# The block_b pipeline of the mixer: the recurrence step, its copy-back, and the staging of the second layer norm's statistics across TensorE, ScalarE and VectorE

A Trainium2 kernel in raw Bass, reviewed for correctness before it was run.

## The reference

~~~python
import numpy as np
import jax
import jax.numpy as jnp
def _softmax(x, axis=-1):
    return jax.nn.softmax(x, axis=axis)
def _gelu(x):
    return jax.nn.gelu(x, approximate=True)
def _silu(x):
    return jax.nn.silu(x)
def _sigmoid(x):
    return jax.nn.sigmoid(x)
def _layernorm(x, axis=-1, eps=1e-05):
    m = jnp.mean(x, axis=axis, keepdims=True)
    v = jnp.var(x, axis=axis, keepdims=True)
    return (x - m) / jnp.sqrt(v + eps)
def _scatter_add(tgt, idx, src, axis=0):
    return tgt.at[idx].add(src)
def _segment_sum(src, seg, n):
    return jax.ops.segment_sum(src, seg, n)
kernel_name = 'mk_seq_preln_d1_jaxref_r4_2e23f5'
def setup_inputs(seed: int=0):
    np.random.seed(seed)
    _w = jnp.asarray
    def _L0_attn_setup():
        import jax, jax.numpy as jnp
        import numpy as np
        B, T, D_MODEL, D_STATE = (8, 512, 256, 64)
        key = jax.random.key(seed)
        ks = jax.random.split(key, 10)
        def lecun(k, shape):
            fan_in = shape[0]
            return jax.random.normal(k, shape, dtype=jnp.float32) / jnp.sqrt(jnp.float32(fan_in))
        return {'x': jax.random.normal(ks[0], (B, T, D_MODEL), dtype=jnp.float32), 'W_in': lecun(ks[1], (D_MODEL, D_STATE)), 'b_in': jnp.zeros((D_STATE,), dtype=jnp.float32), 'W_gate': lecun(ks[2], (D_MODEL, D_MODEL)), 'b_gate': jnp.zeros((D_MODEL,), dtype=jnp.float32), 'W_out': lecun(ks[3], (D_MODEL, D_MODEL)), 'b_out': jnp.zeros((D_MODEL,), dtype=jnp.float32), 'A': lecun(ks[4], (D_STATE, D_STATE)) * 0.1, 'Bm': lecun(ks[5], (D_STATE, D_STATE)), 'C': lecun(ks[6], (D_MODEL, D_STATE)), 'D': lecun(ks[7], (D_MODEL, D_STATE))}
    _L0_attn_in = _L0_attn_setup()
    def _L0_ffn_setup():
        import jax, jax.numpy as jnp
        import numpy as np
        B, T, D, E = (4, 256, 256, 8)
        HD = 4 * D
        key = jax.random.key(seed)
        k1, k2, k3, k4 = jax.random.split(key, 4)
        std = 0.5 * D ** (-0.5)
        bound = 3.0 ** 0.5 * std
        x = jax.random.normal(k1, (B, T, D), dtype=jnp.float32)
        router_w = jax.random.normal(k2, (E, D), dtype=jnp.float32) * 0.02
        expert_fc = jax.random.uniform(k3, (E, D, HD), dtype=jnp.float32, minval=-bound, maxval=bound)
        expert_proj = jax.random.normal(k4, (E, D, HD), dtype=jnp.float32) * 0.02
        return {'x': x, 'router_w': router_w, 'expert_fc': expert_fc, 'expert_proj': expert_proj}
    _L0_ffn_in = _L0_ffn_setup()
    _d = {'L0_attn_x': _L0_attn_in['x'], 'L0_attn_W_in': _L0_attn_in['W_in'], 'L0_attn_b_in': _L0_attn_in['b_in'], 'L0_attn_W_gate': _L0_attn_in['W_gate'], 'L0_attn_b_gate': _L0_attn_in['b_gate'], 'L0_attn_W_out': _L0_attn_in['W_out'], 'L0_attn_b_out': _L0_attn_in['b_out'], 'L0_attn_A': _L0_attn_in['A'], 'L0_attn_Bm': _L0_attn_in['Bm'], 'L0_attn_C': _L0_attn_in['C'], 'L0_attn_D': _L0_attn_in['D'], 'L0_ffn_router_w': _L0_ffn_in['router_w'], 'L0_ffn_expert_fc': _L0_ffn_in['expert_fc'], 'L0_ffn_expert_proj': _L0_ffn_in['expert_proj']}
    _x0 = _d['L0_attn_x']
    _d['L0_attn_x'] = jax.random.normal(jax.random.fold_in(jax.random.key(seed), 1), (2, 2048, 256), dtype=_x0.dtype)
    del _x0
    return _d
def reference(L0_attn_x, L0_attn_W_in, L0_attn_b_in, L0_attn_W_gate, L0_attn_b_gate, L0_attn_W_out, L0_attn_b_out, L0_attn_A, L0_attn_Bm, L0_attn_C, L0_attn_D, L0_ffn_router_w, L0_ffn_expert_fc, L0_ffn_expert_proj):
    def _L0_attn_ref(x, W_in, b_in, W_gate, b_gate, W_out, b_out, A, Bm, C, D):
        import jax, jax.numpy as jnp
        import numpy as np
        B, T, D_MODEL, D_STATE = (8, 512, 256, 64)
        u = x @ W_in + b_in
        gate = jax.nn.sigmoid(x @ W_gate + b_gate)
        u_t_first = jnp.swapaxes(u, 0, 1)
        h0 = jnp.zeros((x.shape[0], A.shape[0]), dtype=x.dtype)
        def step(h, u_t):
            h = h @ A + u_t @ Bm
            return (h, h)
        _, hs = jax.lax.scan(step, h0, u_t_first)
        hs = jnp.swapaxes(hs, 0, 1)
        y = jnp.einsum('btn,dn->btd', hs, C) + jnp.einsum('btn,dn->btd', u, D)
        y = y * gate
        return y @ W_out + b_out
    def _L0_ffn_ref(x, router_w, expert_fc, expert_proj):
        import jax, jax.numpy as jnp
        import numpy as np
        B, T, D, E = (4, 256, 256, 8)
        HD = 4 * D
        logits = jnp.einsum('btd,ed->bte', x, router_w)
        probs = jax.nn.softmax(logits, axis=-1)
        expert_ids = jnp.argmax(probs, axis=-1)
        mask = jax.nn.one_hot(expert_ids, E, dtype=x.dtype)
        h = jnp.einsum('btd,edh->ebth', x, expert_fc)
        h = jnp.square(jax.nn.relu(h))
        out_e = jnp.einsum('ebth,edh->ebtd', h, expert_proj)
        output = jnp.einsum('ebtd,bte->btd', out_e, mask)
        return output
    x = L0_attn_x
    x = x + _L0_attn_ref(_layernorm(x, axis=-1), L0_attn_W_in, L0_attn_b_in, L0_attn_W_gate, L0_attn_b_gate, L0_attn_W_out, L0_attn_b_out, L0_attn_A, L0_attn_Bm, L0_attn_C, L0_attn_D)
    x = x + _L0_ffn_ref(_layernorm(x, axis=-1), L0_ffn_router_w, L0_ffn_expert_fc, L0_ffn_expert_proj)
    return x
_drawn_inputs = setup_inputs
def setup_inputs(seed=0):
    import zlib
    import numpy as np
    out = dict(_drawn_inputs(seed))
    spreads = {'L0_attn_b_in': (0.0, 0.1), 'L0_attn_b_gate': (0.0, 0.324), 'L0_attn_b_out': (0.0, 0.1)}
    factors = {}
    for name, (base, spread) in spreads.items():
        noise = np.random.default_rng([zlib.crc32(name.encode()), seed]).standard_normal(out[name].shape)
        drawn = base * np.exp(spread * noise) if base else spread * noise
        out[name] = jnp.asarray(drawn.astype(out[name].dtype))
    for name, factor in factors.items():
        out[name] = (out[name] * factor).astype(out[name].dtype)
    return out
~~~

## The kernel before

This version passed the check below.

Parts that the change does not touch are left out, as marked.

~~~python
from contextlib import ExitStack
import concourse.bass as bass
from concourse import mybir
ALU = mybir.AluOpType
ACT = mybir.ActivationFunctionType
F32 = mybir.dt.float32
F32R = mybir.dt.float32r
I32 = mybir.dt.int32
U32 = mybir.dt.uint32
AX_X = mybir.AxisListType.X
P = 128
def ssm_moe_kernel(nc, x, w_mix, w_gate, w_out, w_out_t, b_out, bias_cols, a_mat, ab, ab_t, cd_t, fc, proj, out):
    NB, T, D = x.shape
    S = a_mat.shape[0]
    NE = fc.shape[0]
    HD = fc.shape[3]
    KC = D // P
    HC = HD // P
    NJ = P
    L = T // NJ
    NR = NB * L
    NTOK = NB * T
    BC = NB * NJ
    CM, CS = D + NE, D + NE + 1
    ROW = D + NE + 2
    TT = 2 * P
    NT = NTOK // TT + NE - 1
    NSLOT = 2 * (NT + 2)
    WC = KC * HD + HC * D
    EPS = 1e-5
    assert NB == 2 and KC == 2 and S == 64 and L == 16 and HC == 8 and NE == 8 and BC == TT
    x_rows = x.rearrange("b (j i) d -> j b i d", i=L)
    scratch = nc.dram_tensor("x1_rows", (NTOK + 1, ROW), F32, kind="Internal").ap()
    scratch_rows = scratch[0:NTOK, :].rearrange("(b j i) w -> j b i w", b=NB, i=L)
    with ExitStack() as ctx:
        def sem(name):
            return ctx.enter_context(nc.semaphore(name))
        def allocator(stack):
            def sb(name, shape, dt=F32):
                return stack.enter_context(nc.sbuf_tensor(name, shape, dt))
# ... lines 41 to 106 left out
        ycat = sb("ycat", [P, D])
        step_w = sb("step_w", [P, S])
        powers = sb("powers", [S, L + 1, S])
        pow_t = sb("pow_t", [S, 4, S])
# ... lines 111 to 122 left out
        sums_t = sb("sums_t", [P, NB, S])
        carry = sb("carry", [S, 2, NB, NJ])
        stats2 = sb("stats2", [P, 2, NB, 6])
        mv2 = sb("mv2", [P, 2, NB, 2])
        std2 = sb("std2", [P, 2, NB])
        mixer.close()
        sb = allocator(ctx)
# ... lines 130 to 136 left out
        bank01 = ctx.enter_context(nc.psum_tensor("bank01", [P, 2, 512], F32))
        bank = [bank01[:, 0, :], bank01[:, 1, :]]
        bank += [ctx.enter_context(nc.psum_tensor(f"bank{n}", [P, 512], F32)) for n in range(2, 6)]
        bank67 = ctx.enter_context(nc.psum_tensor("bank67", [P, 2, 512], F32))
# ... lines 141 to 143 left out
        s_wl = sem("s_wl")
        s_rawf = sem("s_rawf")
        s_rawp = sem("s_rawp")
        s_const = sem("s_const")
        s_split = sem("s_split")
        s_pmm = sem("s_pmm")
        s_pcp = sem("s_pcp")
        s_yc = sem("s_yc")
        s_ycs = sem("s_ycs")
        s_bm = sem("s_bm")
        s_hu = sem("s_hu")
        s_rx = sem("s_rx")
        s_rp = sem("s_rp")
        s_bn0 = sem("s_bn0")
        s_stat = sem("s_stat")
        s_std = sem("s_std")
        s_xn = sem("s_xn")
        s_xt = sem("s_xt")
        s_xth = sem("s_xth")
        s_xtl = sem("s_xtl")
        s_u = sem("s_u")
        s_us = sem("s_us")
        s_g = sem("s_g")
        s_gs = sem("s_gs")
        s_e = sem("s_e")
        s_ecp = sem("s_ecp")
        s_cmm = sem("s_cmm")
        s_ccp = sem("s_ccp")
        s_bias = sem("s_bias")
        s_h = sem("s_h")
        s_hs0 = sem("s_hs0")
        s_hs1 = sem("s_hs1")
        s_y = sem("s_y")
        s_yg = sem("s_yg")
        s_o = sem("s_o")
        s_x1 = sem("s_x1")
        s_bn = sem("s_bn")
        s_mv = sem("s_mv")
        s_nm = sem("s_nm")
        s_std2 = sem("s_std2")
        s_rc = sem("s_rc")
        s_st = sem("s_st")
        s_rt = sem("s_rt")
        s_exp = sem("s_exp")
        s_cnt = sem("s_cnt")
        s_hot = sem("s_hot")
        s_slot = sem("s_slot")
        s_ids = sem("s_ids")
        s_wsh = sem("s_wsh")
        s_wsp = sem("s_wsp")
        s_wsd = sem("s_wsd")
        s_idc = sem("s_idc")
        s_odc = sem("s_odc")
        s_in = sem("s_in")
        s_xe = sem("s_xe")
        s_xet = sem("s_xet")
        s_xeh = sem("s_xeh")
        s_xel = sem("s_xel")
        s_fc = sem("s_fc")
        s_relu = sem("s_relu")
        s_sqh = sem("s_sqh")
        s_sqs = sem("s_sqs")
# ... lines 206 to 211 left out
        QI = L // 4
        EXP_COUNT = 5
        R_COUNT = 18
        ROUTER = rows[:, :, :, :].rearrange("p b i w -> p i b w")[:, :, :, D:D + NE]
        NEG_MEAN2 = rows[:, :, :, :].rearrange("p b i w -> p i b w")[:, :, :, CM]
        RSTD2 = rows[:, :, :, :].rearrange("p b i w -> p i b w")[:, :, :, CS]
        def by_block(v):
            return v.rearrange("p (i b) e -> p i b e", b=NB)
# ... lines 220 to 223 left out
        NWL = 16 * 5
        HALF = WC // 2
# ... lines 226 to 230 left out
        def _(sp):
            sp.dma_start(ab_t_s[:], ab_t).then_inc(s_ab, 16)
            sp.dma_start(powers[:, L - 1, :], a_mat).then_inc(s_ab, 16)
            def load_x(q):
                for b in range(NB):
                    sp.dma_start(rows[:, b, q * QI:(q + 1) * QI, 0:D],
                                 x_rows[:, b, q * QI:(q + 1) * QI, :]).then_inc(s_x[q], 16)
            load_x(0)
# ... lines 239 to 244 left out
            sp.dma_start(cd_t_s[:], cd_t).then_inc(s_wl, 16)
            sp.dma_start(step_w[:], ab).then_inc(s_wl, 16)
            sp.dma_start(w_ext[:, :, 0:D], w_out.rearrange("(k p) s -> p k s", p=P)).then_inc(s_wl, 16)
            sp.dma_start(w_out_t_s[:], w_out_t.rearrange("(k p) s -> p k s", p=P)).then_inc(s_wl, 16)
# ... lines 249 to 251 left out
            for q in range(4):
                sp.wait_ge(s_nm, (q + 1) * QI)
                sp.wait_ge(s_rc, (q + 1) * QI)
                sp.dma_start(scratch_rows[:, :, q * QI:(q + 1) * QI, :],
                             rows[:, :, q * QI:(q + 1) * QI, :]).then_inc(s_st, 16)
            with sp.Fori(0, NE - 1) as e:
                sp.wait_ge(s_wsd, e + 1)
# ... lines 259 to 264 left out
        def _(pool):
# ... lines 266 to 283 left out
            pool.wait_ge(s_wa, 3 * 16)
            pool.tensor_scalar(w_mix_h[:], w_mix_s[:], 1.0, 0.0, ALU.mult, ALU.add).then_inc(s_split, 1)
            pool.tensor_scalar(w_gate_h[:], w_gate_s[:], 1.0, 0.0, ALU.mult, ALU.add).then_inc(s_split, 1)
            pool.wait_ge(s_split, 2)
            pool.tensor_tensor(w_mix_l[:], w_mix_s[:], w_mix_h[:].bitcast(F32), ALU.subtract).then_inc(s_split, 1)
            pool.tensor_tensor(w_gate_l[:], w_gate_s[:], w_gate_h[:].bitcast(F32), ALU.subtract).then_inc(s_split, 1)
            pool.wait_ge(s_wl, NWL)
            def high_weights(par, nth):
                for n, loaded in enumerate((s_rawf, s_rawp)):
                    wait_apart(pool, (loaded, (nth + 1) * 16))
                    c = slice(n * HALF, (n + 1) * HALF)
                    pool.tensor_scalar(wh[par][:, c], wraw[:, c], 1.0, 0.0, ALU.mult, ALU.add).then_inc(s_wsh, 1)
            def low_weights(par, nth):
                pool.wait_ge(s_wsh, (nth + 1) * 2)
# ... lines 298 to 308 left out
            pool.tensor_tensor(by_block(router_term[:]), all_e(neg_mean[:]), all_rows(sums_r[:, 0, :]),
                               ALU.mult).then_inc(s_rp, 1)
            pool.tensor_tensor(ROUTER, ROUTER, all_e(std[:]), ALU.mult).then_inc(s_rp, 1)
            pool.wait_ge(s_rp, 2)
            pool.tensor_tensor(ROUTER, ROUTER, by_block(router_term[:]), ALU.subtract).then_inc(s_rp, 1)
# ... lines 314 to 368 left out
        def _(act):
            def copies(n, pairs):
                act.wait_ge(s_pmm, n)
                for dst, src in pairs:
                    last = act.copy(dst, src)
                last.then_inc(s_pcp, 1)
            for n, m in enumerate((1, 2, 4, 8)):
                new = bank[5][0:S, 0:m * S]
                pairs = [(powers[:, L - 2 * m:L - m, :].rearrange("p k s -> p (k s)"), new),
# ... lines 378 to 381 left out
            def std1(half):
                h = slice(half * L // 2, (half + 1) * L // 2)
                act.wait_ge(s_stat, 7 * half + 6)
                act.activation(std[:, h, :], var[:, h, :], ACT.Sqrt, bias=eps_s[:, 0:1]).then_inc(s_std, 1)
            act.wait_ge(s_const, 5)
            std1(0)
            copies(5, [(chunk_w[S:2 * S, n * 8:(n + 1) * 8, :].rearrange("p k s -> p (k s)"),
                        bank67[S:2 * S, n, :]) for n in range(2)])
            act.wait_ge(s_wa, 3 * 16)
            def carry_powers(n):
# ... lines 392 to 401 left out
            def high1(i, par, free):
                act.wait_ge(s_xt, i + 1)
                if free:
                    act.wait_ge(s_g, i - 1)
                act.copy(xt_h[:, par, :, :].rearrange("p k c -> p (k c)"), bank[par][:, :]).then_inc(s_xth, 1)
            def block_a(i, par, free, more=True):
                act.wait_ge(s_u, i + 1)
                if free:
                    act.wait_ge(s_e, i - 1)
                    act.wait_ge(s_hu, i - 1)
                act.activation(mix[:, par, :], bank[2][:, 0:BC], ACT.Identity, bias=bias_s[:, 0:1]).then_inc(s_us, 1)
                if more:
                    high1(i + 1, 1 - par, free or par == 1)
                act.wait_ge(s_g, i + 1)
                for m in range(KC):
                    last = act.activation(gate[:, m, bass.ds(i, 1), :].rearrange("p o c -> p (o c)"),
                                          bank[3 + par][:, m * BC:(m + 1) * BC], ACT.Sigmoid,
                                          bias=bias_s[:, 1 + m:2 + m])
                last.then_inc(s_gs, 1)
            high1(0, 0, False)
            for i in range(8):
                block_a(i, i % 2, i >= 2)
                if i < 6:
                    carry_powers(i)
                if i == 5:
                    std1(1)
            with act.Fori(4, L // 2 - 1) as q:
                for par in range(2):
                    block_a(q * 2 + par, par, True)
            block_a(L - 2, 0, True)
            block_a(L - 1, 1, True, more=False)
            act.wait_ge(s_e, L)
            act.copy(ROUTER, bank[5][:, 0:NR * NE].rearrange("p (i b e) -> p i b e", b=NB, e=NE)).then_inc(s_rx, 1)
            act.wait_ge(s_yc, 1)
            act.copy(w_ext[:, :, D:D + NE], bank[3][:, D:D + KC * NE].rearrange("p (m e) -> p m e", e=NE))
            act.copy(sums_r[:], bank[3][:, D + KC * NE:D + (KC + 2) * NE].rearrange("p (n e) -> p n e", e=NE))
            act.copy(ycat[:], bank[3][:, 0:D]).then_inc(s_ycs, 1)
            def block_b(i, par, upto=4 * L):
                if upto == 4 * L or upto < L - 1:
                    act.wait_ge(s_h, i + 1)
                    act.copy(hu[0:S, bass.ds(i + 1, 1), 0:NJ].rearrange("p o c -> p (o c)"),
                             bank[2][0:S, 0:NJ]).then_inc(s_hs0, 1)
                if upto == 4 * L or 1 <= upto < L + 1:
                    act.wait_ge(s_mv, i)
                    if upto >= 3:
                        act.wait_ge(s_rc, i - 2)
                    act.activation(std2[:, 1 - par, :], mv2[:, 1 - par, :, 1], ACT.Sqrt,
                                   bias=eps_s[:, 0:1]).then_inc(s_std2, 1)
            for i in range(4):
                block_b(i, i % 2, i)
            with act.Fori(2, L // 2 - 1) as q:
                for par in range(2):
                    block_b(q * 2 + par, par)
            for i in range(L - 2, L + 1):
                block_b(i, i % 2, i)
            act.wait_ge(s_rt, EXP_COUNT)
            act.activation(prob[:], prob[:], ACT.Exp).then_inc(s_exp, 1)
            def high_x(t):
                act.wait_ge(s_xet, t + 1)
                act.copy(xe_h[:].rearrange("p k c -> p (k c)"), bank[4][:, :]).then_inc(s_xeh, 1)
            act.wait_ge(s_ids, 1)
            high_x(0)
            with act.Fori(0, NE) as e:
                first = act.value_load(bounds[0:1, bass.ds(e, 1)], min_val=0, max_val=NT - 1)
                end = act.value_load(bounds[0:1, bass.ds(e + 1, 1)], min_val=1, max_val=NT)
                with act.Fori(first, end) as t:
                    def square(c):
                        act.wait_ge(s_relu, t * HC + (c + 1))
                        act.activation(hid_h[:, c, :], relu_s[:, c % 4, :], ACT.Square).then_inc(s_sqh, 1)
                    for c in range(HC):
                        act.wait_ge(s_fc, t * HC + (c + 1))
                        if c >= 4:
                            act.wait_ge(s_sqs, t * HC + (c - 3))
                        else:
                            act.wait_ge(s_xel, t + 1)
                        act.activation(relu_s[:, c % 4, :], bank[c % 4][:, 0:TT], ACT.Relu).then_inc(s_relu, 1)
                        if c >= 1:
                            square(c - 1)
                    square(HC - 1)
                    high_x(t + 1)
        @block.tensor
        def _(pe):
            def three_pass(dst, lhs, rhs, start, stop):
                pe.matmul(dst, lhs[1], rhs[0], start=start, stop=False)
                pe.matmul(dst, lhs[0], rhs[1], start=False, stop=False)
                return pe.matmul(dst, lhs[0], rhs[0], start=False, stop=stop)
            def one(dst, lhs, rhs):
                return pe.matmul(dst, lhs, rhs, start=True, stop=True)
            pe.wait_ge(s_ab, 32)
            tr = ab_t_s[0:S, 0:S]
            for n, m in enumerate((1, 2, 4, 8)):
                if n:
                    pe.wait_ge(s_pcp, n)
                one(bank[5][0:S, 0:m * S], tr, powers[:, L - m:L, :].rearrange("p k s -> p (k s)"))
                one(bank[2][0:S, 0:S], powers[:, L - m, :], tr).then_inc(s_pmm, 1)
                tr = pow_t[:, n, :]
            pe.wait_ge(s_pcp, 4)
            pe.wait_ge(s_const, 4)
            for n in range(2):
                last = one(bank67[:, n, :], ab_t_s[0:S, :],
                           powers[:, 1 + 8 * n:9 + 8 * n, :].rearrange("p k s -> p (k s)"))
            last.then_inc(s_pmm, 1)
            def carry_powers(n):
# ... lines 505 to 509 left out
                if n % 2 == 0:
                    one(bank[2][0:S, 0:S], tr, carry_w[:, 3 * r, :])
                    last = one(bank[2][0:S, 2 * S:3 * S], carry_w[:, 3 * r, :], tr)
                else:
                    last = one(bank[2][0:S, 0:2 * S], t2,
                               carry_w[:, 3 * r:3 * r + 2, :].rearrange("p k s -> p (k s)"))
                    if r < 2:
                        last = one(bank[2][0:S, 2 * S:3 * S], carry_w[:, 3 * r + 1, :], t2)
                last.then_inc(s_pmm, 1)
            def turn(src, par, done):
                for k in range(KC):
                    for b in range(NB):
                        last = pe.transpose(bank[par][:, k * BC + b * NJ:k * BC + (b + 1) * NJ],
                                            src[:, par, b, k * P:(k + 1) * P], ident[:])
                last.then_inc(done, 1)
# ... lines 525 to 529 left out
            def block_a(i, par, nth):
                pe.wait_ge(s_xtl, i + 1)
                xs = lambda k: (xt_h[:, par, k, :], xt_l[:, par, k, :])
                if nth:
                    pe.wait_ge(s_us, i)
                if 1 <= nth <= 6:
                    pe.wait_ge(s_pcp, 5 + nth)
                for k in range(KC):
                    last = three_pass(bank[2][:, 0:BC], (w_mix_h[:, k, :], w_mix_l[:, k, :]), xs(k), k == 0, k == KC - 1)
                last.then_inc(s_u, 1)
                if nth >= 2:
                    pe.wait_ge(s_gs, i - 1)
                for m in range(KC):
                    for k in range(KC):
                        w = (w_gate_h[:, k, m * P:(m + 1) * P], w_gate_l[:, k, m * P:(m + 1) * P])
                        last = three_pass(bank[3 + par][:, m * BC:(m + 1) * BC], w, xs(k), k == 0, k == KC - 1)
                last.then_inc(s_g, 1)
                pe.wait_ge(s_us, i + 1)
                for b in range(NB):
                    one(bank[5][:, bass.ds(i * (NB * NE) + b * NE, NE)],
                        mix[0:NE, par, b * NJ:(b + 1) * NJ], ident[0:NE, 0:NE])
                for b in range(NB):
                    last = pe.matmul(bank67[:, b, 0:S], mix[:, par, b * NJ:(b + 1) * NJ],
                                     chunk_w[:, bass.ds(i, 1), :].rearrange("p o s -> p (o s)"),
                                     start=(nth == 0), stop=(nth == L - 1))
# ... lines 555 to 574 left out
            pe.wait_ge(s_wl, NWL)
            pe.wait_ge(s_gs, L)
            pe.wait_ge(s_bm, 1)
            router = [w_mix_s[:, k, 0:NE] for k in range(KC)]
            one(bank[3][:, 0:D], ab_t_s[:], cd_t_s[:])
            stationary = [[w_out_t_s[:, k, m * P:(m + 1) * P] for k in range(KC)] for m in range(KC)]
            stationary += [[ones[:]] * KC, [b_out_m[:, k, :] for k in range(KC)]]
            for n, lhs in enumerate(stationary):
                for k in range(KC):
                    last = pe.matmul(bank[3][:, D + n * NE:D + (n + 1) * NE], lhs[k], router[k],
                                     start=(k == 0), stop=(k == KC - 1))
            last.then_inc(s_yc, 1)
            pe.wait_ge(s_ecp, 1)
            for b in range(NB):
                pe.transpose(bank[b][0:S, 0:NJ], sums_t[:, b, :], ident[:]).then_inc(s_cmm, 1)
            for r in range(4):
                terms = range(1, 4 if r < 3 else 2)
                for b in range(NB):
                    pe.wait_ge(s_ccp, r * NB + b + 1)
                    for k in terms:
                        far = k * 4 ** r
                        last = pe.matmul(bank[b][0:S, far:NJ], carry_w[:, 3 * r + k - 1, :],
                                         carry[:, r % 2, b, 0:NJ - far], start=(k == 1), stop=(k == terms[-1]))
                    last.then_inc(s_cmm, 1)
            def block_b(i, par, upto=4 * L):
                live = lambda lo, hi: upto == 4 * L or lo <= upto < hi
                if live(0, L - 1):
                    if upto == 0:
                        pe.wait_ge(s_ccp, 5 * NB)
                    else:
                        pe.wait_ge(s_hs0, i)
                        pe.wait_ge(s_hs1, i)
                    for b, dst in enumerate((bank[2][0:S, 0:NJ], bank67[0:S, 1, 0:NJ])):
                        last = one(dst, step_w[:], hu[:, bass.ds(i, 1), b * NJ:(b + 1) * NJ]
                                   .rearrange("p o c -> p (o c)"))
                    last.then_inc(s_h, 1)
                if live(0, L):
                    if upto == L - 1:
                        pe.wait_ge(s_hs0, i)
                        pe.wait_ge(s_hs1, i)
                    if upto >= 2:
                        pe.wait_ge(s_yg, i - 1)
                    for m in range(KC):
                        last = one(bank[3 + par][:, m * BC:(m + 1) * BC], ycat[:, m * P:(m + 1) * P],
                                   hu[:, bass.ds(i, 1), :].rearrange("p o c -> p (o c)"))
                    last.then_inc(s_y, 1)
                if live(1, L + 1):
                    pe.wait_ge(s_yg, i)
                    if upto >= 2:
                        pe.wait_ge(s_x1, i - 1)
                    for b in range(NB):
                        for m in range(KC):
                            last = pe.matmul(bank01[:, b, 0:D + NE], yg[:, 1 - par, m, b * NJ:(b + 1) * NJ],
                                             w_ext[:, m, :], start=(m == 0), stop=(m == KC - 1))
                    last.then_inc(s_o, 1)
            pe.wait_ge(s_ycs, 1)
            for i in range(4):
                block_b(i, i % 2, i)
            with pe.Fori(2, L // 2 - 1) as q:
                for par in range(2):
                    block_b(q * 2 + par, par)
            for i in range(L - 2, L + 1):
                block_b(i, i % 2, i)
            pe.wait_ge(s_rt, R_COUNT)
            total = count[1][:, NR - 1, :]
            one(bank[0][:, 0:NE], tri[:], total)
            one(bank[1][:, 0:NE], ones[:], total).then_inc(s_cnt, 1)
            for r in range(NR):
                if r % (NR // 2) == 0:
                    pe.wait_ge(s_hot, 1 + r // (NR // 2))
# ... lines 645 to 657 left out
            with pe.Fori(0, NE // 2) as q:
                for par in range(2):
# ... lines 660 to 663 left out
                    with pe.Fori(first, end) as t:
# ... lines 665 to 672 left out
                        def project(c):
                            pe.wait_ge(s_sql, t * HC + (c + 1))
                            w = slice(KC * HD + c * D, KC * HD + (c + 1) * D)
                            for h in range(2):
                                tok = slice(h * P, (h + 1) * P)
                                last = three_pass(bank67[:, h, 0:D], (hid_h[:, c, tok], hid_l[:, c, tok]),
                                                  (wh[par][:, w], wl[par][:, w]), c == 0, c == HC - 1)
                            return last
# ... lines 681 to 692 left out
        def _(dve):
# ... lines 694 to 698 left out
            def variance(half):
# ... lines 700 to 705 left out
                dve.wait_ge(s_stat, done + 3)
                dve.tensor_scalar(neg_mean[:, h, :], mean_sum[:, h, :], -0.5, None, ALU.mult).then_inc(s_stat, 1)
                dve.scalar_tensor_tensor(out=mean_dif[:, h, :], in0=mean_dif[:, h, :], scalar=0.25,
                                         in1=mean_dif[:, h, :], op0=ALU.mult, op1=ALU.mult).then_inc(s_stat, 1)
                dve.wait_ge(s_stat, done + 5)
                dve.scalar_tensor_tensor(out=var[:, h, :], in0=var_sum[:, h, :], scalar=1.0 / D,
                                         in1=mean_dif[:, h, :], op0=ALU.mult, op1=ALU.add).then_inc(s_stat, 1)
            def inverse(half):
                h = slice(half * L // 2, (half + 1) * L // 2)
                dve.wait_ge(s_std, half + 1)
                dve.reciprocal(rstd[:, h, :], std[:, h, :]).then_inc(s_stat, 1)
                dve.wait_ge(s_stat, 7 * half + 7)
            for q in range(2):
# ... lines 719 to 724 left out
            def norm1(i, par, free):
                if free:
                    dve.wait_ge(s_xt, i - 1)
                for b in range(NB):
                    last = dve.tensor_scalar(xn[:, par, b, :],
                                             rows[:, b, bass.ds(i, 1), 0:D].rearrange("p o d -> p (o d)"),
                                             neg_mean[:, bass.ds(i, 1), b], rstd[:, bass.ds(i, 1), b],
                                             ALU.add, ALU.mult)
                last.then_inc(s_xn, 1)
            def low1(i, par):
# ... lines 735 to 738 left out
            def place_u(i, par):
                dve.wait_ge(s_us, i + 1)
                dve.tensor_copy(hu[S:2 * S, bass.ds(i, 1), :].rearrange("p o c -> p (o c)"),
                                mix[S:2 * S, par, :]).then_inc(s_hu, 1)
            norm1(0, 0, False)
# ... lines 744 to 769 left out
            for k in range(KC):
                last = dve.tensor_scalar(b_out_m[:, k, :], ones[:], bias_s[:, 1 + KC + k:2 + KC + k], None, ALU.mult)
            last.then_inc(s_bm, 1)
            place_u(L - 1, 1)
            dve.memset(hu[0:S, 0, 0:1], 0.0)
            dve.memset(hu[0:S, 0, NJ:NJ + 1], 0.0)
            dve.wait_ge(s_e, L)
            dve.tensor_copy(sums_t[:], bank67[:, :, 0:S]).then_inc(s_ecp, 1)
            for b in range(NB):
                dve.wait_ge(s_cmm, b + 1)
                dve.tensor_copy(carry[:, 0, b, :], bank[b][0:S, 0:NJ]).then_inc(s_ccp, 1)
            for r in range(4):
                for b in range(NB):
                    near = carry[:, r % 2, b, :]
                    far = 4 ** r
                    dve.wait_ge(s_ccp, r * NB + b + 1)
                    if r < 3:
                        dst = carry[:, 1 - r % 2, b, :]
                        dve.tensor_copy(dst[:, 0:far], near[:, 0:far])
                    else:
                        dst = hu[0:S, 0, b * NJ + 1:(b + 1) * NJ]
                        near = near[:, 0:NJ - 1]
                        dve.tensor_copy(dst[:, 0:far], near[:, 0:far])
                    dve.wait_ge(s_cmm, (r + 1) * NB + b + 1)
                    width = near.shape[1]
                    dve.tensor_tensor(dst[:, far:width], bank[b][0:S, far:width], near[:, far:width],
                                      ALU.add).then_inc(s_ccp, 1)
            def low_weights(par, nth, piece=0, pieces=1):
                if piece == 0:
                    wait_apart(dve, (s_wsh, nth * 2 + 1))
                c = slice(piece * HALF // pieces, (piece + 1) * HALF // pieces)
                low = dve.tensor_tensor(wl[par][:, c], wraw[:, c], wh[par][:, c].bitcast(F32), ALU.subtract)
                if piece == pieces - 1:
                    low.then_inc(s_wsd, 1)
            def block_b(i, par, upto=4 * L):
                live = lambda lo, hi: upto == 4 * L or lo <= upto < hi
                if live(0, L - 1):
                    dve.wait_ge(s_h, i + 1)
                    dve.tensor_copy(hu[0:S, bass.ds(i + 1, 1), NJ:BC].rearrange("p o c -> p (o c)"),
                                    bank67[0:S, 1, 0:NJ]).then_inc(s_hs1, 1)
                if live(0, L):
                    dve.wait_ge(s_y, i + 1)
                    if upto >= 2:
                        dve.wait_ge(s_o, i - 1)
                    dve.tensor_tensor(yg[:, par, :, :], bank[3 + par][:, :].rearrange("p (m c) -> p m c", m=KC),
                                      gate[:, :, bass.ds(i, 1), :].rearrange("p m o c -> p m (o c)"),
                                      ALU.mult).then_inc(s_yg, 1)
                if live(2, L + 2):
                    dve.wait_ge(s_std2, i - 1)
                    dve.reciprocal(rows[:, :, bass.ds(i - 2, 1), CS].rearrange("p b o -> p (b o)"),
                                   std2[:, par, :]).then_inc(s_rc, 1)
                if live(1, L + 1):
                    dve.wait_ge(s_o, i)
                    dve.wait_ge(s_bias, i)
                    if upto == 1:
                        dve.wait_ge(s_rp, 4)
                    x1 = rows[:, :, bass.ds(i - 1, 1), 0:CM].rearrange("p b o d -> p b (o d)")
                    dve.tensor_tensor(x1, bank01[:, :, 0:CM], x1, ALU.add).then_inc(s_x1, 1)
                    wait_apart(dve, (s_x1, i))
                    for b in range(NB):
                        last = dve.bn_stats(stats2[:, 1 - par, b, :],
                                            rows[:, b, bass.ds(i - 1, 1), 0:D].rearrange("p o d -> p (o d)"))
                    last.then_inc(s_bn, 1)
                    wait_apart(dve, (s_bn, i))
                    for b in range(NB):
                        last = dve.bn_aggr(mv2[:, 1 - par, b, :], stats2[:, 1 - par, b, :])
                    last.then_inc(s_mv, 1)
                    dve.wait_ge(s_mv, i)
                    dve.tensor_scalar(rows[:, :, bass.ds(i - 1, 1), CM].rearrange("p b o -> p (b o)"),
                                      mv2[:, 1 - par, :, 0], -1.0, None, ALU.mult).then_inc(s_nm, 1)
            for i in range(4):
                block_b(i, i % 2, i)
                if i == 0:
                    low_weights(0, 0)
            with dve.Fori(2, L // 2 - 1) as q:
                for par in range(2):
                    block_b(q * 2 + par, par)
            for i in range(L - 2, L + 2):
                block_b(i, i % 2, i)
            chain = [0]
            def link(ins):
                chain[0] += 1
                ins.then_inc(s_rt, 1)
                dve.wait_ge(s_rt, chain[0])
            def over_e(v):
                return v.unsqueeze(2).to_broadcast([P, NR, NE])
            def over_r(v):
                return v.unsqueeze(1).to_broadcast([P, NR, NE])
            dve.wait_ge(s_nm, L)
            dve.wait_ge(s_rc, L)
            dve.wait_ge(s_x1, L)
            dve.wait_ge(s_const, 9)
            logits = pick[:]
            link(dve.tensor_tensor(by_block(onehot[:]), all_e(NEG_MEAN2), all_rows(sums_r[:, 0, :]), ALU.mult))
            link(dve.tensor_tensor(by_block(prob[:]), ROUTER, by_block(onehot[:]), ALU.add))
            link(dve.tensor_tensor(by_block(logits), by_block(prob[:]), all_e(RSTD2), ALU.mult))
            link(dve.tensor_reduce(rmax[:], logits, AX_X, ALU.max))
            link(dve.tensor_tensor(prob[:], logits, over_e(rmax[:]), ALU.subtract))
            dve.wait_ge(s_exp, 1)
            link(dve.tensor_reduce(rsum[:], prob[:], AX_X, ALU.add))
            link(dve.reciprocal(rmax[:], rsum[:]))
            link(dve.tensor_tensor(pick[:], prob[:], over_e(rmax[:]), ALU.mult))
            link(dve.tensor_reduce(rsum[:], pick[:], AX_X, ALU.max))
            link(dve.tensor_tensor(prob[:], pick[:], over_e(rsum[:]), ALU.is_equal))
            link(dve.tensor_tensor(pick[:], prob[:], over_r(prefer[:]), ALU.mult))
            link(dve.tensor_reduce(rmax[:], pick[:], AX_X, ALU.max))
            link(dve.tensor_tensor(onehot[:], pick[:], over_e(rmax[:]), ALU.is_equal))
            src = onehot
            for n, far in enumerate((1, 2, 4, 8, 16)):
                dst = count[1 - n % 2]
                dve.tensor_copy(dst[:, 0:far, :], src[:, 0:far, :])
                link(dve.tensor_tensor(dst[:, far:, :], src[:, far:, :], src[:, 0:NR - far, :], ALU.add))
                src = dst
            assert chain[0] == R_COUNT
            dve.wait_ge(s_cnt, 1)
            link(dve.tensor_scalar(tiles_i[:], bank[1][:, 0:NE], float(TT - 1), None, ALU.add))
            link(dve.tensor_single_scalar(pos_i[:, 0:NE], tiles_i[:], TT.bit_length() - 1, ALU.logical_shift_right))
            link(dve.tensor_scalar(tiles[:], pos_i[:, 0:NE], 1.0, None, ALU.max))
            es = tiles
            for n, far in enumerate((1, 2, 4)):
                dst = ends[n % 2]
                dve.tensor_copy(dst[:, 0:far], es[:, 0:far])
                link(dve.tensor_tensor(dst[:, far:], es[:, far:], es[:, 0:NE - far], ALU.add))
                es = dst
            dve.memset(bounds[:, 0:1], 0)
            dve.tensor_copy(bounds[:, 1:NE + 1], es[:])
            link(dve.tensor_tensor(ends[1][:], es[:], tiles[:], ALU.subtract))
            link(dve.scalar_tensor_tensor(out=base[:], in0=ends[1][:], scalar=float(TT), in1=bank[0][:, 0:NE],
                                          op0=ALU.mult, op1=ALU.add))
            link(dve.tensor_tensor(pick[:], src[:], over_r(base[:]), ALU.add))
            link(dve.tensor_tensor(prob[:], pick[:], onehot[:], ALU.mult))
            link(dve.tensor_reduce(rsum[:], prob[:], AX_X, ALU.add))
            link(dve.tensor_scalar(pos_i[:], rsum[:], -1.0, None, ALU.add))
            dve.tensor_single_scalar(lo_i[:], pos_i[:], P - 1, ALU.bitwise_and)
            link(dve.tensor_single_scalar(hi_i[:], pos_i[:], P.bit_length() - 1, ALU.logical_shift_right))
# ... lines 905 to 908 left out
            dve.tensor_tensor(slot_r, slot_v, token[:].rearrange("p i b -> p (i b)").unsqueeze(2)
                              .to_broadcast([P, NR, NSLOT]), ALU.mult)
            for n in range(2):
                r = slice(n * NR // 2, (n + 1) * NR // 2)
# ... lines 913 to 915 left out
            dve.wait_ge(s_slot, 1)
            dve.tensor_scalar(ids[:], bank[2][:, 0:NSLOT], float(NTOK), None, ALU.add).then_inc(s_ids, 1)
            def prepare(t):
                dve.wait_ge(s_in, t * 32 + 32)
# ... lines 920 to 929 left out
            def expert_bounds(e):
                return (dve.value_load(bounds[0:1, bass.ds(e, 1)], min_val=0, max_val=NT - 1),
                        dve.value_load(bounds[0:1, bass.ds(e + 1, 1)], min_val=1, max_val=NT))
            def tile(t, split=None):
                def low_square(c):
                    dve.wait_ge(s_sqs, t * HC + (c + 1))
# ... lines 936 to 938 left out
                for c in range(HC):
                    dve.wait_ge(s_relu, t * HC + (c + 1))
                    dve.wait_ge(*((s_sql, t * HC + (c - 3)) if c >= 4 else (s_xel, t + 1)))
                    dve.tensor_tensor(sq_s[:, c % 4, :], relu_s[:, c % 4, :], relu_s[:, c % 4, :],
                                      ALU.mult).then_inc(s_sqs, 1)
                    if c >= 1:
                        low_square(c - 1)
# ... lines 946 to 975 left out
def kernel(**inputs):
# ... lines 977 to 1007 left out
    for name, a in lay.items():
        a = _np.ascontiguousarray(a)
        arrays[f"{name}_dram"] = a
        args.append(nc.dram_tensor(f"{name}_dram", a.shape, _mybir.dt.from_np(a.dtype), kind="ExternalInput").ap())
    nb, t, d = lay["x_in"].shape
    args.append(nc.dram_tensor("out_dram", (nb * t, d), _mybir.dt.float32, kind="ExternalOutput").ap())
# ... lines 1014 to 1017 left out
~~~

## The change

The recurrence step becomes one 256-column matmul into `bank[2]`, copied back whole by ScalarE under a single semaphore `s_hs`. This takes a copy per trip off VectorE. The second layer norm's statistics move one trip later, so that `bn_stats`, the reciprocal and the residual add interleave and VectorE no longer waits for the residual add or `bn_stats` directly behind it. The epilogues of ScalarE and VectorE grow by one trip each to drain the longer pipeline.

~~~diff
--- before.py
+++ after.py
@@ -170,10 +170,9 @@
         s_cmm = sem("s_cmm")
         s_ccp = sem("s_ccp")
         s_bias = sem("s_bias")
         s_h = sem("s_h")
-        s_hs0 = sem("s_hs0")
-        s_hs1 = sem("s_hs1")
+        s_hs = sem("s_hs")
         s_y = sem("s_y")
         s_yg = sem("s_yg")
         s_o = sem("s_o")
         s_x1 = sem("s_x1")
@@ -436,24 +435,25 @@
             act.copy(w_ext[:, :, D:D + NE], bank[3][:, D:D + KC * NE].rearrange("p (m e) -> p m e", e=NE))
             act.copy(sums_r[:], bank[3][:, D + KC * NE:D + (KC + 2) * NE].rearrange("p (n e) -> p n e", e=NE))
             act.copy(ycat[:], bank[3][:, 0:D]).then_inc(s_ycs, 1)
             def block_b(i, par, upto=4 * L):
-                if upto == 4 * L or upto < L - 1:
+                live = lambda lo, hi: upto == 4 * L or lo <= upto < hi
+                if live(0, L - 1):
                     act.wait_ge(s_h, i + 1)
-                    act.copy(hu[0:S, bass.ds(i + 1, 1), 0:NJ].rearrange("p o c -> p (o c)"),
-                             bank[2][0:S, 0:NJ]).then_inc(s_hs0, 1)
-                if upto == 4 * L or 1 <= upto < L + 1:
-                    act.wait_ge(s_mv, i)
-                    if upto >= 3:
-                        act.wait_ge(s_rc, i - 2)
-                    act.activation(std2[:, 1 - par, :], mv2[:, 1 - par, :, 1], ACT.Sqrt,
+                    act.copy(hu[0:S, bass.ds(i + 1, 1), :].rearrange("p o c -> p (o c)"),
+                             bank[2][0:S, 0:BC]).then_inc(s_hs, 1)
+                if live(2, L + 2):
+                    act.wait_ge(s_mv, i - 1)
+                    if upto >= 4:
+                        act.wait_ge(s_rc, i - 3)
+                    act.activation(std2[:, par, :], mv2[:, par, :, 1], ACT.Sqrt,
                                    bias=eps_s[:, 0:1]).then_inc(s_std2, 1)
             for i in range(4):
                 block_b(i, i % 2, i)
             with act.Fori(2, L // 2 - 1) as q:
                 for par in range(2):
                     block_b(q * 2 + par, par)
-            for i in range(L - 2, L + 1):
+            for i in range(L - 2, L + 2):
                 block_b(i, i % 2, i)
             act.wait_ge(s_rt, EXP_COUNT)
             act.activation(prob[:], prob[:], ACT.Exp).then_inc(s_exp, 1)
             def high_x(t):
@@ -601,18 +601,14 @@
                 if live(0, L - 1):
                     if upto == 0:
                         pe.wait_ge(s_ccp, 5 * NB)
                     else:
-                        pe.wait_ge(s_hs0, i)
-                        pe.wait_ge(s_hs1, i)
-                    for b, dst in enumerate((bank[2][0:S, 0:NJ], bank67[0:S, 1, 0:NJ])):
-                        last = one(dst, step_w[:], hu[:, bass.ds(i, 1), b * NJ:(b + 1) * NJ]
-                                   .rearrange("p o c -> p (o c)"))
-                    last.then_inc(s_h, 1)
+                        pe.wait_ge(s_hs, i)
+                    one(bank[2][0:S, 0:BC], step_w[:],
+                        hu[:, bass.ds(i, 1), :].rearrange("p o c -> p (o c)")).then_inc(s_h, 1)
                 if live(0, L):
                     if upto == L - 1:
-                        pe.wait_ge(s_hs0, i)
-                        pe.wait_ge(s_hs1, i)
+                        pe.wait_ge(s_hs, i)
                     if upto >= 2:
                         pe.wait_ge(s_yg, i - 1)
                     for m in range(KC):
                         last = one(bank[3 + par][:, m * BC:(m + 1) * BC], ycat[:, m * P:(m + 1) * P],
@@ -802,50 +798,48 @@
                 if piece == pieces - 1:
                     low.then_inc(s_wsd, 1)
             def block_b(i, par, upto=4 * L):
                 live = lambda lo, hi: upto == 4 * L or lo <= upto < hi
-                if live(0, L - 1):
-                    dve.wait_ge(s_h, i + 1)
-                    dve.tensor_copy(hu[0:S, bass.ds(i + 1, 1), NJ:BC].rearrange("p o c -> p (o c)"),
-                                    bank67[0:S, 1, 0:NJ]).then_inc(s_hs1, 1)
                 if live(0, L):
                     dve.wait_ge(s_y, i + 1)
                     if upto >= 2:
                         dve.wait_ge(s_o, i - 1)
                     dve.tensor_tensor(yg[:, par, :, :], bank[3 + par][:, :].rearrange("p (m c) -> p m c", m=KC),
                                       gate[:, :, bass.ds(i, 1), :].rearrange("p m o c -> p m (o c)"),
                                       ALU.mult).then_inc(s_yg, 1)
                 if live(2, L + 2):
-                    dve.wait_ge(s_std2, i - 1)
-                    dve.reciprocal(rows[:, :, bass.ds(i - 2, 1), CS].rearrange("p b o -> p (b o)"),
-                                   std2[:, par, :]).then_inc(s_rc, 1)
+                    wait_apart(dve, (s_x1, i - 1))
+                    for b in range(NB):
+                        last = dve.bn_stats(stats2[:, par, b, :],
+                                            rows[:, b, bass.ds(i - 2, 1), 0:D].rearrange("p o d -> p (o d)"))
+                    last.then_inc(s_bn, 1)
+                if live(3, L + 3):
+                    dve.wait_ge(s_std2, i - 2)
+                    dve.reciprocal(rows[:, :, bass.ds(i - 3, 1), CS].rearrange("p b o -> p (b o)"),
+                                   std2[:, 1 - par, :]).then_inc(s_rc, 1)
                 if live(1, L + 1):
                     dve.wait_ge(s_o, i)
                     dve.wait_ge(s_bias, i)
                     if upto == 1:
                         dve.wait_ge(s_rp, 4)
                     x1 = rows[:, :, bass.ds(i - 1, 1), 0:CM].rearrange("p b o d -> p b (o d)")
                     dve.tensor_tensor(x1, bank01[:, :, 0:CM], x1, ALU.add).then_inc(s_x1, 1)
-                    wait_apart(dve, (s_x1, i))
+                if live(2, L + 2):
+                    wait_apart(dve, (s_bn, i - 1))
                     for b in range(NB):
-                        last = dve.bn_stats(stats2[:, 1 - par, b, :],
-                                            rows[:, b, bass.ds(i - 1, 1), 0:D].rearrange("p o d -> p (o d)"))
-                    last.then_inc(s_bn, 1)
-                    wait_apart(dve, (s_bn, i))
-                    for b in range(NB):
-                        last = dve.bn_aggr(mv2[:, 1 - par, b, :], stats2[:, 1 - par, b, :])
+                        last = dve.bn_aggr(mv2[:, par, b, :], stats2[:, par, b, :])
                     last.then_inc(s_mv, 1)
-                    dve.wait_ge(s_mv, i)
-                    dve.tensor_scalar(rows[:, :, bass.ds(i - 1, 1), CM].rearrange("p b o -> p (b o)"),
-                                      mv2[:, 1 - par, :, 0], -1.0, None, ALU.mult).then_inc(s_nm, 1)
+                    dve.wait_ge(s_mv, i - 1)
+                    dve.tensor_scalar(rows[:, :, bass.ds(i - 2, 1), CM].rearrange("p b o -> p (b o)"),
+                                      mv2[:, par, :, 0], -1.0, None, ALU.mult).then_inc(s_nm, 1)
             for i in range(4):
                 block_b(i, i % 2, i)
                 if i == 0:
                     low_weights(0, 0)
             with dve.Fori(2, L // 2 - 1) as q:
                 for par in range(2):
                     block_b(q * 2 + par, par)
-            for i in range(L - 2, L + 2):
+            for i in range(L - 2, L + 3):
                 block_b(i, i % 2, i)
             chain = [0]
             def link(ins):
                 chain[0] += 1
~~~

## The check

The check is the build for the chip, then a run in the instruction-level simulator with its race detector on. The run must end, and the outputs must be finite and agree with the reference within bounds. The ways it can end:

A. it passes
B. a data race: two accesses to the same memory (SBUF, PSUM or DRAM) that nothing orders, a PSUM bank conflict among them
C. a semaphore race: a wait that different increments can meet, or an increment or clear that is not ordered with a wait and can change what the wait sees
D. deadlock or hang: instructions wait on each other for ever, whether the build finds the cycle, the simulator stops, or the run times out
E. NaN or inf turns up in an output or on the way
F. wrong values: finite, but they differ from the reference by more than the check allows
G. a read of memory that was never written or still holds another tile's data, or an access out of bounds
H. the build refuses the kernel: no space, an operand or instruction that the hardware rules do not allow, or a check of the builder such as low-precision accumulation
I. the chip stops the program with an error

## The review, before the run

Notation: trip i runs 0..3 unrolled, 4..13 in `Fori(2, L // 2 - 1)`, then the tail. The tails now end at 16 (PE), 17 (ACT) and 18 (DVE).

**Recurrence, `bank[2]` and `hu`.**
- PE trip i waits `s_hs >= i`, writes `bank[2][0:S, 0:BC]` and raises `s_h` to i+1. ACT trip i waits `s_h >= i+1`, copies all 256 columns to `hu[0:S, i+1]` and raises `s_hs` to i+1.
- That one pair orders both the RAW on `hu` and the WAR on `bank[2]`. Writes and reads of the bank never overlap.
- Trips 0..14 give 15 increments, and trip 15 waits for 15 before the `y` matmul.
- Trip 0 waits `s_ccp >= 10`: 2 initial copies plus 4*2 rounds. The last DVE increments follow the memsets and every `place_u`, so dropping the DVE-side `s_hs1` wait loses no ordering for the u half.
- Earlier users of `bank[2]` are finished: PE has waited `s_us >= 16` and the `s_pcp` counts in `block_a`.
- 256 fp32 columns fit one bank, and the `y` matmul already uses the same moving operand.
- `bank67` now has no user here between `sums_t` (guarded by `s_ecp`) and the experts.

**Statistics counts.** On DVE trip i:

| Step | Row | Count after | Trips |
|---|---|---|---|
| `bn_stats` | i-2 | `s_bn` = i-1 | 2..17 |
| `reciprocal` | i-3 | `s_rc` = i-2 | 3..18 |
| residual add | i-1 | `s_x1` = i | 1..16 |
| `bn_aggr`, negated mean | i-2 | `s_mv`, `s_nm` = i-1 | 2..17 |

ACT trips 2..17 raise `s_std2` to i-1. Every total is 16, so `dve.wait_ge(s_rc, L)` and SP's `(q + 1) * QI` waits still mean the same rows. SP reads rows only after both `s_nm` and `s_rc`.

**Double buffers.**
- `mv2[par]`: written by DVE at i, read by ACT at i, rewritten at i+2. DVE trip i+2 first waits `s_std2 >= i`, which covers ACT trips up to i+1. The reciprocal that carries this wait stands before `bn_aggr` in the code.
- `std2[par]`: written by ACT at i, read by DVE at i+1 as `std2[:, 1 - par, :]`, rewritten at i+2 behind `s_rc >= i-1`, which is exactly DVE trip i+1. ACT trips 2 and 3 are first writes, and trip 4 waits for 1.
- `stats2[par]`: the `s_mv` wait in trip i finishes its reader before the rewrite at i+2.
- Same-engine RAW: `s_x1 >= i-1` before `bn_stats`, `s_bn >= i-1` before `bn_aggr`, and `s_mv >= i-1` before the negation. Each value matches its producer.
- `bank01`, `yg` and `bank[3+par]` keep their old waits (`s_x1`, `s_o`, `s_yg`), and their counts have not moved.

**Deadlock.**
- DVE trip i needs `s_std2 >= i-2` from ACT trip i-1. That needs `s_mv >= i-2` from DVE trip i-1 and `s_rc >= i-4` from DVE trip i-2.
- PE trip i needs `s_hs` from ACT trip i-1, and `s_yg` and `s_x1` from DVE trip i-1. All of these point backwards.
- Tail: DVE 17 needs `s_std2 >= 15` (ACT 16). ACT 17 needs `s_mv >= 16` (DVE 17) and `s_rc >= 14` (DVE 16). DVE 18 needs `s_std2 >= 16` (ACT 17). The tail drains.

**Indices.** Inside the loop `i - 3` runs 1..10. DVE 18 touches row 15 and DVE 3 touches row 0. `live` skips absent stages in the unrolled trips.

**Aliasing.** The mixer stack is closed and its space may be reused. The router chain waits for `s_rc` at 16, which follows ACT's last `std2` write and all its `hu` copies.

**Numerics.** The operations and dtypes are the same, and only the grouping of columns changes. Nothing is read before it is written.

**Least trusted place.** The `mv2` WAR between ACT and DVE has no wait of its own and leans on the reciprocal's `s_std2` wait. It holds with a trip to spare. Omitted lines could still name the removed semaphores, but nothing shown suggests it.

Chances: A 90%, B 4%, C 1%, D 2%, E 0.5%, F 1%, G 0.5%, H 1%, I 0%.

Forecast: A

## The result

The version passed the check.

## Which parts matter

Each of these was run through the same check:

- the change without its part at lines 828 to 847 (from `wait_apart(dve, (s_x1, i))`) of the kernel before: failed with a data race ("RaceCondition: Single-core race (core 0) / READ(stats2) without proper synchronization with prior op WRITE(stats2) which is DVE instruction #147, but this READ is only synchronized with DVE instructions through #146. / Prior Instruction I-2488 : DVE BNStats out=[dt.float32@stats2_set+12:[[24, 128], [1, 6]]] in=[dt.float32@rows_set+266:[[8512, 128], [1, 256]]] ")

## Why

**Vector statistics chain.** In trip i of the new `block_b`, `bn_stats` waits `wait_apart(dve, (s_x1, i - 1))` for the residual add of row i-2, which raised `s_x1` to i-1 one trip earlier. Its increment takes `s_bn` to i-1, and `wait_apart(dve, (s_bn, i - 1))` before `bn_aggr` asks for that number. `dve.wait_ge(s_mv, i - 1)` then guards the negated mean. Threshold and producer match because each trip from 2 to 17 makes exactly one `s_bn` and one `s_mv` increment. The body of `wait_apart` is left out above; it is taken here as a wait on the named count.

**The run without the change's part at lines 828 to 847 decides this point.** It kept the old statistics block and the old tail range beside the new early `bn_stats`.
- In trip 1 the old block raises `s_bn` to 1.
- In trip 2 the new `bn_stats` raises it to 2, and the old one, writing slot 1 for row 1, takes it to 3.
- The old `wait_apart(dve, (s_bn, i))` asks only for 2 there, which the earlier group already met. `bn_aggr` can then read `stats2` ahead of the write it needs.

The tool's addresses agree. `stats2_set+12` is slot 1 (2 × 6 elements per slot), and `rows_set+266` is one `ROW` in, so row 1 of batch 0. The tool reports a READ synchronized only "through #146" against a write that is #147. Being on the same engine did not excuse the pair. The Trainium skill's page "VectorE: DVE Perf Modes" says that the drain after a Vector instruction does not make a same-engine read after a write safe, and that AWS's compiler treats such a pair as needing a semaphore.

**Recurrence.** TensorE trip i, from 1 on, waits `pe.wait_ge(s_hs, i)`, writes `bank[2][0:S, 0:BC]` and raises `s_h` to i+1. ScalarE waits for i+1, copies all 256 columns and raises `s_hs` to i+1. This one pair orders the read of `hu` and the reuse of the bank. It suffices because both halves now have one writer; before, two engines copied and each raised its own semaphore. The u half of `hu` comes from `place_u`, which stands before the carry adds that TensorE awaits with `pe.wait_ge(s_ccp, 5 * NB)`, 10 increments (2 copies plus 8 adds).

**Double buffers across engines.**
- `std2[:, par, :]` is written by ScalarE in trip i and read by the reciprocal in trip i+1 as `std2[:, 1 - par, :]`. ScalarE rewrites it in trip i+2 behind `act.wait_ge(s_rc, i - 3)`, which then asks for i-1, the count after that reciprocal. The wait on `s_mv` in the same ScalarE trip covers this too: it asks for i+1, which `bn_aggr` raises in VectorE's trip i+2, after that reciprocal in program order.
- `mv2[:, par, ...]` is read by ScalarE in trip i and rewritten by `bn_aggr` in trip i+2. The reciprocal ahead of it in trip i+2 waits `s_std2 >= i`, one trip more than needed.

**Tails.** `bn_stats` and `Sqrt` run in trips 2 to 17 and the reciprocal in 3 to 18, 16 times each. ScalarE's `range(L - 2, L + 2)` and VectorE's `range(L - 2, L + 3)` give just those last trips. If ScalarE's tail still ended at trip 16, `s_std2` would stop at 15, and VectorE's trip 18 would wait for 16 for ever (not run).

**Not settled.** Only one part of the change was left out in a run of its own. The merge of the recurrence, the ScalarE shift and the extra tail trips are supported by the passing run and the counts above, not by separate runs. That run also dropped several lines together, though the reported instruction pins the first failure.

## On a chip

The pass says nothing about whether the single copy and the later statistics make the kernel faster on a chip; nothing shown measures that. The Vector waits should stay there: the skill page on VectorE reports stale same-engine reads measured on trn2 between two consecutive Vector instructions with no semaphore. In those measurements one intervening Vector instruction also removed the staleness, and the run above does not show what a chip would do with its pair, which had one between.

## The review in hindsight

The forecast was right. The deciding step was the count table with "Same-engine RAW: `s_x1 >= i-1` before `bn_stats`, `s_bn >= i-1` before `bn_aggr`, and `s_mv >= i-1` before the negation. Each value matches its producer." The run with the old block left in failed at the `stats2` read behind the `s_bn` wait, where a second `bn_stats` group made the threshold refer to an earlier group.

The place it trusted least, `mv2` between ScalarE and VectorE, was closed correctly by the `s_std2` wait with a trip to spare.

One small gap: the deadlock paragraph does not list the same-trip waits `dve.wait_ge(s_y, i + 1)` and `dve.wait_ge(s_o, i)`. They add no cycle. TensorE raises both in trip i, and from trip 1 on its waits there are only for `s_hs` from ScalarE's trip i-1 and `s_yg` and `s_x1` from VectorE's trips up to i-1.

## What to carry to other kernels

When a pipeline stage moves to another trip, recompute for every semaphore the count after each producer and compare it with each threshold. One extra increment per trip lets a wait pass on an earlier group. Producer and consumer being on the same Vector queue does not order a write and a read: the race detector reported exactly that pair once the threshold no longer named the right `bn_stats`. Move the producer, its wait and the threshold together, as this change does.
